# A change to a kernel

A Trainium2 kernel in raw Bass. Each change is traced through the code before it is run; then its result is given, and at the end why.

## The inputs

The reference program's inputs, by name, type and shape:

~~~text
x: float32 [4, 256, 128]
ctx_512: float32 [4, 1601, 64]
L0_attn_Wq: float32 [128, 256]
L0_attn_Wk: float32 [128, 256]
L0_attn_Wv: float32 [128, 256]
L0_attn_Wo: float32 [256, 128]
L0_xattn_Wk: float32 [128, 128]
L0_xattn_bk: float32 [128]
L0_xattn_Wq: float32 [128, 128]
L0_xattn_bq: float32 [128]
L0_xattn_Wv: float32 [128, 128]
L0_xattn_bv: float32 [128]
L0_xattn_Wck: float32 [64, 128]
L0_xattn_bck: float32 [128]
L0_xattn_Wcq: float32 [128, 128]
L0_xattn_bcq: float32 [128]
L0_xattn_Wcv: float32 [64, 128]
L0_xattn_bcv: float32 [128]
L0_xattn_Wp: float32 [128, 128]
L0_xattn_bp: float32 [128]
L0_ffn_gate_W: float32 [8, 128]
L0_ffn_W_gate: float32 [8, 512, 128]
L0_ffn_W_up: float32 [8, 512, 128]
L0_ffn_W_down: float32 [8, 128, 512]
L1_attn_w_qkv: float32 [3072, 128]
L1_attn_w_fproj: float32 [64, 32]
L1_attn_b_fproj: float32 [64]
L1_attn_w_out: float32 [128, 1024]
L1_attn_b_out: float32 [128]
L1_xattn_ln1_g: float32 [128]
L1_xattn_ln1_b: float32 [128]
L1_xattn_ln2_g: float32 [128]
L1_xattn_ln2_b: float32 [128]
L1_xattn_a1_wq: float32 [16, 128, 32]
L1_xattn_a1_wk: float32 [16, 128, 32]
L1_xattn_a1_wv: float32 [16, 128, 32]
L1_xattn_a1_li1_w: float32 [512, 128]
L1_xattn_a1_li1_b: float32 [128]
L1_xattn_a1_lnx_g: float32 [128]
L1_xattn_a1_lnx_b: float32 [128]
L1_xattn_a1_lny_g: float32 [128]
L1_xattn_a1_lny_b: float32 [128]
L1_xattn_a1_ln3_g: float32 [128]
L1_xattn_a1_ln3_b: float32 [128]
L1_xattn_a1_li2_w: float32 [128, 512]
L1_xattn_a1_li2_b: float32 [512]
L1_xattn_a1_li3_w: float32 [512, 128]
L1_xattn_a1_li3_b: float32 [128]
L1_xattn_a2_wq: float32 [16, 128, 32]
L1_xattn_a2_wk: float32 [16, 64, 32]
L1_xattn_a2_wv: float32 [16, 64, 32]
L1_xattn_a2_li1_w: float32 [512, 128]
L1_xattn_a2_li1_b: float32 [128]
L1_xattn_a2_lnx_g: float32 [128]
L1_xattn_a2_lnx_b: float32 [128]
L1_xattn_a2_lny_g: float32 [64]
L1_xattn_a2_lny_b: float32 [64]
L1_xattn_a2_ln3_g: float32 [128]
L1_xattn_a2_ln3_b: float32 [128]
L1_xattn_a2_li2_w: float32 [128, 512]
L1_xattn_a2_li2_b: float32 [512]
L1_xattn_a2_li3_w: float32 [512, 128]
L1_xattn_a2_li3_b: float32 [128]
L1_ffn_centroids: float32 [8, 128]
L1_ffn_ln_g: float32 [8, 128]
L1_ffn_ln_b: float32 [8, 128]
L1_ffn_w1: float32 [8, 512, 128]
L1_ffn_b1: float32 [8, 512]
L1_ffn_w2: float32 [8, 128, 512]
L1_ffn_b2: float32 [8, 128]
~~~

## The kernel

This version passes the check below. Parts that the changes do not touch are left out, as marked.

~~~python
import itertools
from contextlib import ExitStack
import numpy as np
import concourse.bass as bass
from concourse import mybir
F32 = mybir.dt.float32
BF16 = mybir.dt.bfloat16
ALU = mybir.AluOpType
ACT = mybir.ActivationFunctionType
AX = mybir.AxisListType
P = 128
B = 4
N = 256
C = 128
CC = 64
T_CTX = 1601
# ... lines 17 to 19 left out
H = 16
# ... lines 21 to 28 left out
EXP_LN = "natural_log_exp_and_others"
# ... lines 30 to 36 left out
        self.base = CREDIT
    def at(self, n):
        return n + self.base
# ... lines 40 to 43 left out
        self.sems = {}
def columns(widths):
    at, n = {}, 0
    for name, w in widths:
        at[name] = (n, w)
# ... lines 49 to 70 left out
def rounds(eng, end, n, body):
    assert end % n == 0 and end > n
    with eng.Fori(0, end // n) as i:
        for r in range(n):
            body(i * n + r, r)
def stage_setup(nc, k, ctx, d):
    def sb(name, shape, dt=F32):
        return ctx.enter_context(nc.sbuf_tensor(name, shape, dt))
    k.ps = ctx.enter_context(nc.psum_tensor("ps", [P, 8, 512], F32))
# ... lines 80 to 102 left out
        k.sems[name] = Sem(ctx, nc, name)
    sems = k.sems
# ... lines 105 to 118 left out
            f = sems["filled"]
# ... lines 120 to 142 left out
    sems["filled"].passed(16)
def stage_norm(nc, k, src, dst, gain=None, shift=None):
    vec, act = k.sems["vec"], k.sems["act"]
# ... lines 146 to 222 left out
class Scratch:
    def __init__(self, nc, name, D, T, which, exact=False, thin=False):
        self.D, self.T = D, T
# ... lines 226 to 228 left out
        self.R = D * self.spp
# ... lines 230 to 253 left out
        for ps, slot, n, part, rep in self.moves:
            i = tile[:, part:part + 1, :].broadcast_to([P, n, width]) if rep else tile[:, part:part + n, :]
            sp.dma_start(self.ap[ps, bass.ds(row0, P), slot:slot + n, col0:col0 + width], i).then_inc(sem.s, 16)
    def load_pairs(self, sp, sem, dst, s, G, low):
        R, D = self.R, self.D
# ... lines 259 to 267 left out
        for half in range(2):
            at = 64 * half
            sp.dma_start(dst[at:at + low, :, :], v[half][0:low]).then_inc(sem.s, 16)
            sp.dma_start(dst[at + low + 2:at + 2 + R, :, :], v[half][low:R]).then_inc(sem.s, 16)
    def load(self, sp, sem, dst, s, G):
        D, R = self.D, self.R
# ... lines 274 to 280 left out
        for ps in range(self.passes):
            v = self.ap[ps].rearrange("r s t -> (r s) t")[bass.ds(s * (G * R), G * R), :]
            sp.dma_start(dst[0:R, ps, :, :], v.rearrange("(g r) t -> r g t", g=G)).then_inc(sem.s, 16)
class Values:
    def __init__(self, nc, name, D, T):
        self.D, self.T = D, T
        self.DP = max(D, 32)
        self.G = P // self.DP
# ... lines 289 to 294 left out
LAG = 2
def stage_project(nc, k, name, heads, values):
    mm, read, act, vec, pool = (k.sems[n] for n in ("mm", "read", "act", "vec", "pool"))
# ... lines 298 to 303 left out
    before = []
# ... lines 305 to 307 left out
    if values:
        vsrc, vw, vbias, vals = values
        D, DP = vals.D, vals.DP
    with ExitStack() as ctx:
# ... lines 312 to 321 left out
        with nc.Block() as block:
# ... lines 323 to 333 left out
            def _(a):
                for u in range(U + LAG):
# ... lines 336 to 343 left out
                    if u >= LAG:
                        w_ = u - LAG
                        a.wait_ge(pool.s, pool.at(w_ + 1))
                        a.activation(part[:, w_ % RING, 1, :], rest[:, w_ % RING, :], ACT.Copy).then_inc(act.s, 1)
            @block.vector
            def _(v):
                for u in range(U + LAG):
# ... lines 351 to 354 left out
                    if u >= LAG:
                        w_ = u - LAG
                        v.wait_ge(act.s, act.at(seconds(w_, U)))
                        v.tensor_tensor(part[:, w_ % RING, 2, :], rest[:, w_ % RING, :], part[:, w_ % RING, 1, :],
                                        ALU.subtract).then_inc(vec.s, 1)
                for t in range(NV):
# ... lines 361 to 366 left out
                    else:
                        v.tensor_tensor(o, i, vbias.rearrange("p (h d) -> p h d", d=D), ALU.add).then_inc(read.s, 1)
# ... lines 369 to 399 left out
def stage_attention(nc, k, name, T, scale, mask, qs, ks, vals, out):
# ... lines 401 to 403 left out
    passes, R, G, DP = qs.passes, qs.R, vals.G, vals.DP
    paired = cross and passes == 1 and R == 48
    SR = 64 if fp32 else 32 if paired else 96
    NSH = 1 if fp32 else 2
    RS = R if fp32 or paired else SR
    KR = R + NSH
    GC = G // 2 if paired else G
    ident = k.ident if fp32 else k.identb
    NS = BH // G
    KT = KT_CTX if cross else 2
    NBUF = 4
    CW = 401
    if cross:
        slots = [(qt, g, 1, c) for g in range(G) for qt in range(2) for c in range(4)]
        if paired:
# ... lines 419 to 423 left out
        slots = [(qt, g, 2, 0) for qt in range(2) for g in range(0, G, 2)]
    groups = [[kt] for kt in range(KT)] if G == 4 else [[0, 1]]
    NG = len(groups)
    folded = DP > vals.D
# ... lines 428 to 445 stand in the diff
            return ctx.enter_context(nc.sbuf_tensor(name + "_" + n, shape, dtype))
        TOP = 64 + KR if paired else SR + NSH
        qb = sb("qb", [TOP, NBUF, passes, GC, N], dt)
        kflat = sb("kb", [TOP, NBUF * passes * GC * T], dt)
        kb = kflat[:, :].rearrange("p (n a g t) -> p n a g t", n=NBUF, a=passes, g=GC)
        qz = sb("qz", [TOP, NBUF, GC, N], dt) if paired else None
# ... lines 452 to 457 left out
        sums = sb("sums", [P, 2, 2 * N])
# ... lines 459 to 472 left out
        with nc.Block() as block:
            @block.sync
            def _(sp):
                def load_qk(s, buf):
                    if paired:
                        qs.load_pairs(sp, ops[buf], qz[:, buf, :, :], s, G, SR)
                        ks.load_pairs(sp, ops[buf], kb[:, buf, 0, :, :], s, G, SR)
                        qs.load_pairs(sp, ops[buf], qb[:, buf, 0, :, :], s, G, SR)
                        return
                    for dst, scr in ((qb, qs), (kb, ks)):
                        scr.load(sp, ops[buf], dst[:, buf, :, :, :], s, G)
                def load_values(s, vb):
                    v = vals.ap[bass.ds(s, 1), :, :].rearrange("s t c -> (s t) c")
                    n = (KT - 1) * P if cross else T
                    sp.dma_start(vs[:, vb, 0:n // P, :],
                                 v[0:n, :].rearrange("(k p) c -> p k c", p=P)).then_inc(arrived[vb].s, 16)
                    if cross:
                        sp.dma_start(vs[0:TAIL, vb, KT - 1, :], v[n:T, :]).then_inc(arrived[vb].s, 16)
                def load(s, buf, more=NBUF):
                    sp.wait_ge(probs_used.s, s * NG + probs_used.base)
                    if more > 2:
# ... lines 494 to 505 stand in the diff
            @block.tensor
            def _(pe):
                def score_slot(s, buf, j):
                    if j == 0:
                        pe.wait_ge(ops[buf].s, (s - buf) * (16 * NDMA // NBUF) + (16 * NDMA + ops[buf].base))
                    pe.wait_ge(scores_read.s, (s * NSL + (j - 1)) + scores_read.base)
                    if slots[j] is None:
                        spread_denominators(s, (buf + 1) % 2, buf * NSL + j)
                        return
                    qt, g0, ng, c = slots[j]
                    bank = k.ps[:, (buf * NSL + j) % 2, :]
# ... lines 517 to 541 left out
                def transposed_scores(s, buf, grp):
                    ring = (buf * NG + grp) % 2
                    if grp == 0:
                        pe.wait_ge(shift_in.s, (s + 1) + shift_in.base)
                    pe.wait_ge(exp_done.s, (s * NG + (grp - 1)) + exp_done.base)
# ... lines 547 to 565 left out
                def weigh(s, buf, grp, between=()):
                    ring = (buf * NG + grp) % 2
                    pe.wait_ge(exp_done.s, (s * NG + (grp + 1)) + exp_done.base)
                    if grp == 0:
                        pe.wait_ge(out_read.s, s + out_read.base)
                        pe.wait_ge(arrived[buf % 2].s,
                                   (s - buf % 2) * (8 * NVD) + (16 * NVD + arrived[buf % 2].base))
                    if mask == "after":
                        pe.wait_ge(masked.s, (s * NG + (grp + 1)) + masked.base)
                    for kt in groups[grp]:
                        rows = tile_rows(kt)
                        last = kt == KT - 1
                        for ones in (False,) if folded else (False, True):
                            for g in range(G):
# ... lines 580 to 583 left out
                                if ones or mask != "after":
                                    ins = pe.matmul(o[:, q0:N], w, pr, start=(kt == 0 and not ones), stop=last,
                                                    skip_group_check=True)
# ... lines 587 to 589 left out
                                if kt == 1:
                                    ins = pe.matmul(o[:, 0:P], w, pr[:, 0:P], start=False, stop=last,
                                                    skip_group_check=True)
# ... lines 593 to 595 left out
                    ins.then_inc(probs_used.s, 1)
                def spread_denominators(m, par, index):
                    pe.wait_ge(out_read.s, (m - 2) + out_read.base)
                    pe.matmul(k.ps[:, index % 2, 0:N], k.spread[:, :], sums[:, par, 0:N],
                              start=True, stop=True).then_inc(scores.s, 1)
                def last_denominators(s):
                    index = NS * NSL + (s - (NS - 2))
                    pe.wait_ge(scores_read.s, index - 1 + scores_read.base)
                    spread_denominators(s + 2, (s - 1) % 2, index)
                def step(s, buf, more=NBUF):
                    for grp in range(NG):
                        here = range(grp * NSL // NG, (grp + 1) * NSL // NG) if more > 1 else ()
                        n = len(here)
                        a_, b_ = (n, n) if NG == 1 else (max(0, n - 2), max(0, n - 1)) if cross else ((n + 1) // 2,) * 2
                        ahead, middle, beside = here[0:a_], here[a_:b_], here[b_:]
                        if NG == 1 and more > 0:
                            shift_rows(s + 1, buf + 1)
                        for j in ahead:
                            score_slot(s + 2, (buf + 2) % NBUF, j)
                        if grp < NG - 1:
                            transposed_scores(s, buf, grp + 1)
                        elif more > 0:
                            transposed_scores(s + 1, (buf + 1) % NBUF, 0)
                        for j in middle:
                            score_slot(s + 2, (buf + 2) % NBUF, j)
                        if NG > 1 and grp == 0 and more > 0:
                            shift_rows(s + 1, buf + 1)
# ... lines 623 to 630 stand in the diff
                shift_rows(0, 0)
                transposed_scores(0, 0, 0)
                rounds(pe, NS - NBUF, NBUF, step)
                for r in range(NBUF):
                    step(NS - NBUF + r, r, more=NBUF - 1 - r)
                if folded:
# ... lines 637 to 651 stand in the diff
                        if cross:
                            i, o = bank[:, 0:CW], mxp[:, qt * G + g0, c:c + 1]
                        else:
                            n = P if mask == "causal" and qt == 0 else N
# ... lines 656 to 663 stand in the diff
                        v.tensor_reduce(mx[:, buf % 2, :], mxp[:, :, :], AX.X, ALU.max).then_inc(vec.s, 1)
                        v.wait_ge(vec.s, s * VI + (1 + vec.base))
                    if fp32:
                        v.tensor_scalar(high, mx[:, buf % 2, :], -1.0, None, ALU.mult).then_inc(negmax.s, 1)
                    else:
                        v.tensor_scalar(high, mx[:, buf % 2, :], -1.0, None, ALU.mult).then_inc(vec.s, 1)
# ... lines 670 to 703 stand in the diff
                for r in range(NBUF):
                    both(NS - NBUF + r, r, more=(r < NBUF - 3))
            @block.scalar
            def _(a):
                def shift(s, buf):
                    a.wait_ge(shift_t.s, (s + 1) + shift_t.base)
                    for g in range(0, G, 2):
                        to = (qb[32 * g + SR:32 * g + SR + NSH, buf, 0, :, :] if paired
                              else qb[SR:SR + NSH, buf, 0, g:g + 2, :])
# ... lines 713 to 719 stand in the diff
                        n = G * P if mask == "causal" and grp == 1 else len(groups[grp]) * G * N
                        a.wait_ge(st_ready.s, (s * NG + (grp + 1)) + st_ready.base)
                        a.wait_ge(probs_used.s, (s * NG + (grp - 1)) + probs_used.base)
                        banks = k.ps[:, 2 + 2 * ring:4 + 2 * ring, :].rearrange("p a b -> p (a b)")
                        a.activation(prob[0:rows, ring, 0:n], banks[0:rows, 0:n], ACT.Exp,
# ... lines 725 to 746 stand in the diff
                    g_.memset(ones_of_k(64 + SR), ONES).then_inc(filled.s, 1)
                if RS == R and not paired:
                    g_.memset(kb[SR:SR + NSH, :, 0, :, :] if fp32 else ones_of_k(SR), 1.0 if fp32 else ONES).then_inc(
                        filled.s, 1)
                g_.wait_ge(filled.s, filled.at(NF))
                def masks(s, buf):
                    keep = k.keep_kq[:, :].unsqueeze(1).broadcast_to([P, G, P])
                    for kt in range(2):
                        ring = (buf * NG + kt) % 2
                        g_.wait_ge(exp_done.s, (s * NG + (kt + 1)) + exp_done.base)
                        g_.wait_ge(probs_used.s, (s * NG + (kt - 1)) + probs_used.base)
                        i = prob[:, ring, :].rearrange("p (g n) -> p g n", g=G)
# ... lines 759 to 765 stand in the diff
                    if mask == "after" and more:
                        masks(s + 1, (buf + 1) % NBUF)
                    divide(s, buf)
                if mask == "after":
                    masks(0, 0)
                rounds(g_, NS - NBUF, NBUF, both)
                for r in range(NBUF):
# ... lines 773 to 779 stand in the diff
def stage_long(nc, k, name, scale, qs, ks, vals, spare, out):
    NS, G, KT, NBUF, SLOTS, EARLY = BH // 4, 4, KT_CTX, 4, 16, 6
    SR, KR, LOADS = 32, 50, 36
    (scores, scores_read, negmax, shift_t, shift_in, st_ready, exp_done, probs_used, out_read, spread_t, logged, inverted,
     divided, vec, filled, vfilled, widened) = (k.sems[n] for n in (
         "scores", "scores_read", "negmax", "shift_t", "shift_in", "st_ready", "exp_done", "probs_used", "out_read", "mm2",
         "act", "inverted", "divided", "vec", "filled", "vfilled", "pool"))
# ... lines 787 to 801 left out
    with ExitStack() as ctx:
        def sb(n, shape, dtype=F32):
            return ctx.enter_context(nc.sbuf_tensor(name + "_" + n, shape, dtype))
        qb = sb("qb", [64 + KR, NBUF, 2, N], BF16)
        qz = sb("qz", [64 + KR, NBUF, 2, N], BF16)
        kflat = sb("kb", [64 + KR, NBUF * 2 * T_CTX], BF16)
        kb = kflat[:, :].rearrange("p (n g t) -> p n g t", n=NBUF, g=2)
# ... lines 809 to 813 left out
        sums = sb("sums", [P, 2, N])
# ... lines 815 to 818 left out
        with nc.Block() as block:
# ... lines 820 to 836 left out
            def _(g_):
                for r in (SR, 64 + SR):
                    g_.memset(qz[r:r + 2, 0, :, :], 0.0).then_inc(filled.s, 1)
                g_.memset(kflat[64 + SR:64 + SR + 2, 0:2 * T_CTX].bitcast(F32), ONES).then_inc(filled.s, 1)
                g_.wait_ge(filled.s, filled.at(3))
                g_.memset(vs[:, :, :, :], 1.0).then_inc(filled.s, 1)
                g_.wait_ge(filled.s, filled.at(4))
                def widen(s):
                    b, j = divmod(s, 4)
                    if s > 1:
                        g_.wait_ge(probs_used.s, probs_used.at((s - 1) * KT))
# ... lines 848 to 853 left out
                for r in (SR, 64 + SR):
                    g_.memset(qz[r:r + 2, 1:NBUF, :, :], 0.0).then_inc(filled.s, 1)
                g_.memset(kflat[64 + SR:64 + SR + 2, 2 * T_CTX:].bitcast(F32), ONES).then_inc(filled.s, 1)
                g_.wait_ge(filled.s, filled.at(7))
                for s in range(NS):
                    if s + 1 < NS:
                        widen(s + 1)
                    g_.wait_ge(inverted.s, inverted.at(s + 1))
                    g_.tensor_tensor(out[:, s * N:(s + 1) * N], sums[:, s % 2, :], inv[:, s % 2, :],
                                     ALU.mult).then_inc(divided.s, 1)
            @block.tensor
            def _(pe):
                def free(unit):
# ... lines 867 to 871 left out
                    elif kind == "shift":
                        pe.wait_ge(shift_in.s, shift_in.at(2 * n + 2))
                    else:
                        pe.wait_ge(logged.s, logged.at(n + 1))
                def plain_scores(i):
                    s, j = divmod(i, SLOTS)
                    gg, qt, c = j // 8, j // 4 % 2, j % 4
                    if i == SLOTS:
                        pe.wait_ge(filled.s, filled.at(7))
                        pe.wait_ge(vfilled.s, vfilled.at(2))
                    if j == 0:
                        pe.wait_ge(ops[s % NBUF].s, ops[s % NBUF].at(16 * LOADS * (s // NBUF + 1)))
                    if i > 1:
                        pe.wait_ge(scores_read.s, scores_read.at(i - 1))
# ... lines 886 to 900 left out
                def transposed_scores(n):
                    s, t = divmod(n, KT)
                    rows = tile_rows(t)
                    if t == 0:
                        pe.wait_ge(shift_in.s, shift_in.at(2 * s + 2))
# ... lines 906 to 915 left out
                def weigh(n):
# ... lines 917 to 919 left out
                    if t == 0:
                        pe.wait_ge(out_read.s, out_read.at(s))
# ... lines 922 to 926 left out
                    ins.then_inc(probs_used.s, 1)
                def denominators(s):
                    unit = ("spread", s, 0)
                    free(unit)
                    pe.wait_ge(out_read.s, out_read.at(s + 1))
                    pe.matmul(k.ps[:, bank(unit), 0:N], k.spread[:, :], sums[:, s % 2, :],
                              start=True, stop=True).then_inc(spread_t.s, 1)
                pe.wait_ge(filled.s, filled.at(3))
                pe.wait_ge(vfilled.s, vfilled.at(1))
# ... lines 936 to 977 left out
            def _(a):
# ... lines 979 to 986 left out
                def exponent(n, h):
# ... lines 988 to 991 left out
                    a.activation(prob[0:rows, n % 3, h, :], k.ps[0:rows, bank(("part", n, h)), :], ACT.Exp,
                                 scale=scale).then_inc(exp_done.s, 1)
                def results(s):
                    a.wait_ge(probs_used.s, probs_used.at((s + 1) * KT))
                    if s > 1:
                        a.wait_ge(divided.s, divided.at(s - 1))
                    a.activation(sums[:, s % 2, :], k.ps[:, 6, 0:N], ACT.Copy).then_inc(out_read.s, 1)
                def invert(s):
                    a.wait_ge(spread_t.s, spread_t.at(s + 1))
                    a.activation(lg[:, s % 2, :], k.ps[:, bank(("spread", s, 0)), 0:N], ACT.Ln).then_inc(logged.s, 1)
                    a.wait_ge(logged.s, logged.at(s + 1))
                    a.activation(inv[:, s % 2, :], lg[:, s % 2, :], ACT.Exp, scale=-1.0).then_inc(inverted.s, 1)
# ... lines 1004 to 1020 left out
    mm2, vec = k.sems["mm2"], k.sems["vec"]
# ... lines 1022 to 1050 left out
def stage_project_rotary(nc, k, w1, wf, q, kk, vv, spare):
    mm, mm2, act, vec, turn, pool = (k.sems[n] for n in ("mm", "mm2", "act", "vec", "read", "pool"))
# ... lines 1053 to 1058 left out
    with ExitStack() as ctx:
# ... lines 1060 to 1078 left out
        with nc.Block() as block:
# ... lines 1080 to 1131 left out
            def _(a):
                for n, (t, half) in enumerate(vunits):
                    a.wait_ge(mm2.s, mm2.at(n + 1))
                    a.activation(vv[:, t, half * 512:(half + 1) * 512], k.ps[:, 4 + n % 4, :],
                                 ACT.Copy).then_inc(act.s, 1)
# ... lines 1137 to 1142 left out
def stage_wide(nc, k, name, scale, q, kk, vv, spare, out):
    NS, D = B * 8, 64
    (scores, scores_read, negmax, shift_t, shift_in, st_ready, exp_done, probs_used, sums_used, out_read, logged, inverted,
     divided, added, vec) = (k.sems[n] for n in (
         "scores", "scores_read", "negmax", "shift_t", "shift_in", "st_ready", "exp_done", "probs_used", "mm2", "out_read",
         "act", "inverted", "divided", "pool", "vec"))
    with ExitStack() as ctx:
        def sb(n, shape, dtype=F32):
            return ctx.enter_context(nc.sbuf_tensor(name + "_" + n, shape, dtype))
# ... lines 1152 to 1158 stand in the diff
        inv = spare[:, 0:2 * N].rearrange("p (n c) -> p n c", n=2)
        def head(h):
            return slice(D * h, D * h + D)
        def at(s):
            return s // 8, s % 8
        with nc.Block() as block:
# ... lines 1165 to 1168 left out
            def _(v):
                v.memset(onesb[:, :], 1.0)
# ... lines 1171 to 1173 left out
        with nc.Block() as block:
            @block.tensor
            def _(pe):
                def plain_scores(s):
                    b, j = at(s)
                    if s > 0:
                        pe.wait_ge(scores_read.s, scores_read.at(2 * s))
# ... lines 1181 to 1186 left out
                def shift_rows(s):
                    pe.wait_ge(negmax.s, negmax.at(s + 1))
                    pe.wait_ge(shift_in.s, shift_in.at(s))
                    for qt in range(2):
                        for h in range(2):
                            ins = pe.matmul(k.ps[head(h), 7, qt * P:(qt + 1) * P], negm[:, s % 2, 2 * h + qt, :],
                                            k.identb[:, :], start=True, stop=True)
                    ins.then_inc(shift_t.s, 1)
                def transposed_scores(s):
                    b, j = at(s)
                    if s > 1:
                        pe.wait_ge(exp_done.s, exp_done.at(s - 1))
                    pe.wait_ge(shift_in.s, shift_in.at(s + 1))
                    for t in range(2):
# ... lines 1201 to 1210 stand in the diff
                    pe.wait_ge(exp_done.s, exp_done.at(s + 1))
                    pe.wait_ge(out_read.s, out_read.at(s))
                    for t in range(2):
                        for h in range(2):
                            ins = pe.matmul(k.ps[head(h), 6, 0:N], vv[:, 2 * b + t, j * P + h * D:j * P + (h + 1) * D],
                                            prob[:, s % 3, h, t, :], start=(t == 0), stop=(t == 1), skip_group_check=True)
                    ins.then_inc(probs_used.s, 1)
                    pe.wait_ge(added.s, added.at(s + 1))
                    for h in range(2):
                        ins = pe.matmul(k.ps[head(h), 6, N:2 * N], k.ones[:, 0:D], both[:, s % 2, h, :],
                                        start=False, stop=True, skip_group_check=True)
# ... lines 1222 to 1232 left out
            def _(v):
                for s in range(NS):
                    for h in range(2):
                        v.wait_ge(scores.s, scores.at(2 * s + h + 1))
                        v.tensor_reduce(mx[:, s % 2, 2 * h:2 * h + 2], k.ps[:, h, :].rearrange("p (q n) -> p q n", q=2),
                                        AX.X, ALU.max).then_inc(scores_read.s, 1)
                    v.wait_ge(scores_read.s, scores_read.at(2 * s + 2))
# ... lines 1240 to 1247 left out
            def _(a):
                def exponent(s):
                    a.wait_ge(st_ready.s, st_ready.at(s + 1))
                    if s > 2:
                        a.wait_ge(probs_used.s, probs_used.at(s - 2))
                        a.wait_ge(added.s, added.at(s - 2))
                    b0 = 2 + s % 2 * 2
                    a.activation(prob[:, s % 3, :, :, :].rearrange("p h t n -> p (h t n)"),
                                 k.ps[:, b0:b0 + 2, :].rearrange("p a b -> p (a b)"), ACT.Exp,
                                 scale=scale).then_inc(exp_done.s, 1)
                def shift(s):
# ... lines 1259 to 1265 stand in the diff
                        a.wait_ge(divided.s, divided.at(s - 1))
                    a.activation(sums[:, s % 2, N:2 * N], k.ps[:, 6, N:2 * N], ACT.Ln).then_inc(logged.s, 1)
                    a.activation(sums[:, s % 2, 0:N], k.ps[:, 6, 0:N], ACT.Copy).then_inc(out_read.s, 1)
                    a.wait_ge(logged.s, logged.at(s + 1))
                    a.activation(inv[:, s % 2, :], sums[:, s % 2, N:2 * N], ACT.Exp, scale=-1.0).then_inc(inverted.s, 1)
# ... lines 1271 to 1278 left out
            def _(g_):
# ... lines 1280 to 1285 left out
                def divide(s):
                    g_.wait_ge(inverted.s, inverted.at(s + 1))
                    g_.wait_ge(out_read.s, out_read.at(s + 1))
                    g_.tensor_tensor(out[:, s * N:(s + 1) * N], sums[:, s % 2, 0:N], inv[:, s % 2, :],
                                     ALU.mult).then_inc(divided.s, 1)
# ... lines 1291 to 1299 left out
def stage_project_resident(nc, k, units, vsrc, vw, vv):
    mm, act, vec = (k.sems[n] for n in ("mm", "act", "vec"))
# ... lines 1302 to 1305 left out
    with nc.Block() as block:
# ... lines 1307 to 1322 left out
        def _(a):
            for u in range(0, len(jobs), 2):
                a.wait_ge(mm.s, mm.at(u + 1))
                a.activation(place(u), k.ps[:, u % 8, :], ACT.Copy).then_inc(act.s, 1)
# ... lines 1327 to 1334 left out
def stage_narrow(nc, k, name, scale, q, kk, vv, out):
    NS, G, D = B * 4, 4, 32
    (scores, scores_read, negmax, shift_t, shift_in, st_ready, exp_done, probs_used, out_read, logged, inverted, divided,
     masked, vec) = (k.sems[n] for n in (
         "scores", "scores_read", "negmax", "shift_t", "shift_in", "st_ready", "exp_done", "probs_used", "out_read", "act",
         "inverted", "divided", "masked", "vec"))
    with ExitStack() as ctx:
        def sb(n, shape, dtype=F32):
            return ctx.enter_context(nc.sbuf_tensor(name + "_" + n, shape, dtype))
# ... lines 1344 to 1350 stand in the diff
        inv = sb("inv", [P, 2, N])
        def head(g):
            return slice(D * g, D * g + D)
        with nc.Block() as block:
            @block.gpsimd
# ... lines 1356 to 1358 left out
            def _(v):
                v.memset(onesb[:, :], 1.0)
            @block.scalar
            def _(a):
                a.preload_act_table_set(EXP_LN)
        with nc.Block() as block:
            @block.tensor
            def _(pe):
                def plain_scores(s, pair):
                    b, j = divmod(s, 4)
                    if s > 0 or pair > 0:
                        pe.wait_ge(scores_read.s, scores_read.at(2 * s + pair))
                    for qt in range(2):
                        for h in range(2):
                            g = 2 * pair + h
                            ins = pe.matmul(k.ps[:, h, qt * N:(qt + 1) * N], q[head(g), j, b * N + qt * P:b * N + (qt + 1) * P],
                                            kk[head(g), j, b * N:(b + 1) * N], start=True, stop=True)
                    ins.then_inc(scores.s, 1)
                def shift_rows(s):
                    pe.wait_ge(negmax.s, negmax.at(s + 1))
                    pe.wait_ge(shift_in.s, shift_in.at(s))
                    for qt in range(2):
                        for g in range(G):
                            ins = pe.matmul(k.ps[head(g), 7, qt * P:(qt + 1) * P], negm[:, s % 2, qt, g, :],
                                            k.identb[:, :], start=True, stop=True)
                    ins.then_inc(shift_t.s, 1)
                def transposed_scores(s):
                    b, j = divmod(s, 4)
                    pe.wait_ge(exp_done.s, exp_done.at(s))
                    pe.wait_ge(shift_in.s, shift_in.at(s + 1))
# ... lines 1389 to 1398 stand in the diff
                    pe.wait_ge(masked.s, masked.at(2 * s + 2))
                    pe.wait_ge(out_read.s, out_read.at(s))
                    for t in range(2):
                        for g in range(G):
                            w = vv[:, 2 * b + t, j * P + g * D:j * P + (g + 1) * D]
                            ins = pe.matmul(k.ps[head(g), 6, t * P:(t + 1) * P], w, pm[:, s % 2, t, g, :],
                                            start=(t == 0), stop=(t == 0), skip_group_check=True)
                    for g in range(G):
                        w = vv[:, 2 * b + 1, j * P + g * D:j * P + (g + 1) * D]
                        ins = pe.matmul(k.ps[head(g), 6, 0:P], w, prob[:, s % 2, g, 1, 0:P], start=False, stop=True,
                                        skip_group_check=True)
# ... lines 1410 to 1413 left out
                    ins.then_inc(probs_used.s, 1)
# ... lines 1415 to 1426 left out
            def _(v):
                def maxima(s, pair):
                    v.wait_ge(scores.s, scores.at(2 * s + pair + 1))
                    v.tensor_reduce(mx[:, s % 2, 2 * pair:2 * pair + 2, :],
                                    k.ps[:, 0:2, :].rearrange("p h (q n) -> p h q n", q=2), AX.X,
                                    ALU.max).then_inc(scores_read.s, 1)
                def split(s):
                    v.wait_ge(scores_read.s, scores_read.at(2 * s + 2))
# ... lines 1435 to 1442 left out
                def masks(s):
                    keep = k.keep_kq[:, :].unsqueeze(1).broadcast_to([P, G, P])
                    v.wait_ge(exp_done.s, exp_done.at(s + 1))
                    if s > 1:
                        v.wait_ge(probs_used.s, probs_used.at(s - 1))
                    for t in range(2):
                        v.tensor_tensor(pm[:, s % 2, t, :, :], prob[:, s % 2, :, t, t * P:(t + 1) * P], keep,
                                        ALU.mult).then_inc(masked.s, 1)
                def divide(s):
                    v.wait_ge(inverted.s, inverted.at(s + 1))
                    v.wait_ge(out_read.s, out_read.at(s + 1))
                    v.tensor_tensor(out[:, s * N:(s + 1) * N], sums[:, s % 2, 0:N], inv[:, s % 2, :],
                                    ALU.mult).then_inc(divided.s, 1)
                for s in range(-3, NS):
# ... lines 1457 to 1462 left out
                    if s + 3 < NS:
                        maxima(s + 3, 1)
# ... lines 1465 to 1467 left out
            def _(a):
                def exponent(s):
                    a.wait_ge(st_ready.s, st_ready.at(s + 1))
                    if s > 1:
                        a.wait_ge(probs_used.s, probs_used.at(s - 1))
                    a.activation(prob[:, s % 2, :, :, :].rearrange("p g t n -> p g (t n)"), k.ps[:, 2:6, :], ACT.Exp,
                                 scale=scale).then_inc(exp_done.s, 1)
                def shift(s):
# ... lines 1476 to 1482 stand in the diff
                        a.wait_ge(divided.s, divided.at(s - 1))
                    a.activation(sums[:, s % 2, N:2 * N], k.ps[:, 6, N:2 * N], ACT.Ln).then_inc(logged.s, 1)
                    a.activation(sums[:, s % 2, 0:N], k.ps[:, 6, 0:N], ACT.Copy).then_inc(out_read.s, 1)
                    a.wait_ge(logged.s, logged.at(s + 1))
                    a.activation(inv[:, s % 2, :], sums[:, s % 2, N:2 * N], ACT.Exp, scale=-1.0).then_inc(inverted.s, 1)
# ... lines 1488 to 1494 left out
    for s_, n_ in ((scores, 2 * NS), (scores_read, 2 * NS), (negmax, NS), (shift_t, NS), (shift_in, NS), (st_ready, NS),
# ... lines 1496 to 1521 left out
        self.index = {slot: n for n, slot in enumerate(self.reads)}
# ... lines 1523 to 1531 left out
class ContextRows:
    def __init__(self, nc, k, ctx, ctx_rows, cT):
        def sb(n, shape, dtype=F32):
            return ctx.enter_context(nc.sbuf_tensor("c1_" + n, shape, dtype))
        self.k, self.source, self.cT = k, ctx_rows, cT
        self.loaded, self.cleared, self.turned, self.kept, self.vec, self.act = (
            k.sems[n] for n in ("rows_in", "rows_cleared", "rows_turned", "rows_kept", "rows_vec", "rows_act"))
# ... lines 1539 to 1553 left out
    def moments(self, v, n):
        b, step = divmod(n, 6)
# ... lines 1556 to 1574 left out
    def roots(self, a):
        a.wait_ge(self.vec.s, self.vec.at(6 * B))
        a.activation(self.lg[:, :, :], self.var[:, :, :], ACT.Ln, bias=self.k.eps[:, 0:1]).then_inc(self.act.s, 1)
        a.wait_ge(self.act.s, self.act.at(1))
        a.activation(self.rs[:, :, :], self.lg[:, :, :], ACT.Exp, scale=-0.5).then_inc(self.act.s, 1)
    def scaled(self, v, n):
# ... lines 1581 to 1583 left out
        v.tensor_tensor(self.both[:, b % 2, :, half * CC:(half + 1) * CC], self.rows[:, b, :, :],
                        self.rs[:, b, :].unsqueeze(2).broadcast_to([P, KT_CTX, CC]), ALU.mult).then_inc(self.vec.s, 1)
# ... lines 1586 to 1606 left out
def stage_cross(nc, k, name, scale, cT, wk, wv, srcT, wq, q, qh, ql, both, out):
    NS = B * 4
    G = 4
    W = KT_CTX * P
    turns = Turns(NS, KT_CTX)
    (scores, scores_read, made, taken, negmax, st_ready, exp_done, probs_used, out_read, logged, inverted, divided,
     split, vec, added, asked, copied, parted, stored, first, first_read) = (k.sems[n] for n in (
# ... lines 1614 to 1632 left out
    with ExitStack() as ctx:
        def sb(n, shape, dtype=F32):
            return ctx.enter_context(nc.sbuf_tensor(name + "_" + n, shape, dtype))
# ... lines 1636 to 1638 left out
        kb = sb("kb", [96, 2, G, T_CTX], BF16)
        qb = sb("qb", [96, 2, G, N], BF16)
        vs = sb("vs", [P, 3, KT_CTX, P])
        prob = sb("prob", [P, 3, G, 512])
        onesb = sb("onesb", [P, P], BF16)
        shiftT = sb("shiftT", [P, 2, 2 * N], BF16)
# ... lines 1645 to 1647 left out
        sums = k.xT[:, :].rearrange("p (n c) -> p n c", n=2)
# ... lines 1649 to 1660 left out
        with nc.Block() as block:
            @block.tensor
            def _(pe):
# ... lines 1664 to 1709 left out
                def transposed_scores(s, p):
# ... lines 1711 to 1717 left out
                    for t in ts:
                        rows = tile_rows(t)
                        for g in range(G):
                            r = slice(32 * g, 32 * g + 32)
                            pe.matmul(k.ps[0:rows, 2 + g, (t % 2) * N:(t % 2 + 1) * N],
                                      k32[r, s % 4, t * P:t * P + rows], q[r, part(s), cols], start=(t == ts[0]), stop=False,
                                      skip_group_check=True)
# ... lines 1725 to 1837 left out
            def _(a):
                def exponent(s, p):
# ... lines 1840 to 1848 left out
                    a.activation(prob[0:rows, n % 3, :, 0:w], k.ps[0:rows, 2:6, 0:w], ACT.Exp,
                                 scale=scale).then_inc(exp_done.s, 1)
# ... lines 1851 to 1977 left out
def stage_context(nc, k, name, wk, wv, kbias, vbias, scratch, vals, cT, pitch):
    D, HD = scratch.D, H * scratch.D
# ... lines 1980 to 1989 left out
    kmm, vmm, act, vec, pool, read = (k.sems[n] for n in ("mm", "mm2", "act", "vec", "pool", "read"))
# ... lines 1991 to 1993 left out
        def sb(n, shape, dtype=F32):
            return ctx.enter_context(nc.sbuf_tensor(name + "_" + n, shape, dtype))
# ... lines 1996 to 2080 left out
    mm, vec = k.sems["mm"], k.sems["vec"]
# ... lines 2082 to 2095 left out
    mm, vec, act = k.sems["mm"], k.sems["vec"], k.sems["act"]
    REST = SINK_ITERS - 1
    with ExitStack() as ctx:
        def sb(n, shape):
            return ctx.enter_context(nc.sbuf_tensor("sink_" + n, shape, F32))
# ... lines 2101 to 2180 left out
    vec = k.sems["vec"]
    with ExitStack() as ctx:
        def sb(n, shape):
            return ctx.enter_context(nc.sbuf_tensor(name + "_" + n, shape, F32))
# ... lines 2185 to 2216 left out
    mm, mm2, read, act, vec = (k.sems[n] for n in ("mm", "mm2", "read", "act", "vec"))
# ... lines 2218 to 2227 left out
        def sb(n, shape, dtype=F32):
            return ctx.enter_context(nc.sbuf_tensor(name + "_" + n, shape, dtype))
# ... lines 2230 to 2382 left out
    mm, mm2, act, vec = (k.sems[n] for n in ("mm", "mm2", "act", "vec"))
# ... lines 2384 to 2431 left out
    vec, act = k.sems["vec"], k.sems["act"]
# ... lines 2433 to 2689 left out
~~~

## The check

Each version is built for the chip and then run in the instruction-level simulator with its race detector on. The run must end, and the outputs must be finite and agree with the reference within bounds. A version can fail by a data race, a semaphore race, a deadlock, NaN or inf, wrong values, a read of memory that it has not written, or a refusal by the build. The simulator fills memory that was never written with NaN and refuses most reads of bytes that still belong to an earlier tile.

## Change 1, to the kernel above

~~~diff
--- before.py
+++ after.py
@@ -428,18 +428,17 @@
     if folded:
         slots.insert((len(slots) + 1) // NG - 1, None)
     NSL = len(slots)
-    PIECES = 2 if NSL == 2 else 4
     (scores, scores_read, negmax, shift_t, shift_in, st_ready, exp_done, probs_used, out_read,
-     masked, vec, filled, divided, inverted) = (k.sems[n] for n in (
+     masked, vec, filled, divided, inverted, logged) = (k.sems[n] for n in (
          "scores", "scores_read", "negmax", "shift_t", "shift_in", "st_ready", "exp_done", "probs_used",
-         "out_read", "masked", "vec", "filled", "divided", "inverted"))
+         "out_read", "masked", "vec", "filled", "divided", "inverted", "act"))
     ops = [k.sems["ops%d" % n] for n in range(NBUF)]
     arrived = [k.sems["values%d" % n] for n in range(2)]
     NDMA = 12 if paired else qs.loads + ks.loads
     NVD = 2 if cross else 1
     VI = cross + (not fp32)
-    NF = (3 if paired else 2 if RS > R else 1) + folded
-    NVF = 1 if paired else 3 if RS > R else 0
+    NF = (3 if paired else 2 * NBUF if RS > R else 1) + folded
+    NVF = 1 if paired else 2 * NBUF + 1 if RS > R else 0
     vfilled = k.sems["vfilled"]
     with ExitStack() as ctx:
         def sb(n, shape, dtype=F32):
@@ -494,12 +493,15 @@
                         load_qk(s + 3, (buf + 3) % NBUF)
                     if more > 0:
                         load_values(s + 1, (buf + 1) % 2)
+                for r in range(3):
+                    if RS > R:
+                        sp.wait_ge(filled.s, filled.at(folded + 2 * r + 2))
+                        sp.wait_ge(vfilled.s, vfilled.at(2 * r + 3))
+                    load_qk(r, r)
+                load_values(0, 0)
                 if RS > R:
                     sp.wait_ge(filled.s, filled.at(NF))
                     sp.wait_ge(vfilled.s, vfilled.at(NVF))
-                for r in range(3):
-                    load_qk(r, r)
-                load_values(0, 0)
                 rounds(sp, NS - NBUF, NBUF, load)
                 for r in range(NBUF):
                     load(NS - NBUF + r, r, more=NBUF - 1 - r)
@@ -623,8 +625,8 @@
                         weigh(s, buf, grp, beside)
                         if folded and grp == 0 and more <= 1:
                             last_denominators(NS - 1 - more)
-                pe.wait_ge(filled.s, filled.at(NF))
-                pe.wait_ge(vfilled.s, vfilled.at(NVF))
+                pe.wait_ge(filled.s, filled.at(min(NF, folded + 2)))
+                pe.wait_ge(vfilled.s, vfilled.at(min(NVF, 3)))
                 for r in range(2):
                     for j in range(NSL):
                         score_slot(r, r, j)
@@ -637,15 +639,13 @@
                     last_denominators(NS)
             @block.vector
             def _(v):
-                def maxima(s, buf, between=None):
+                def maxima(s, buf):
                     v.wait_ge(negmax.s, (s - 1) + negmax.base)
-                    held = 0
                     for j, slot in enumerate(slots):
                         v.wait_ge(scores.s, (s * NSL + (j + 1)) + scores.base)
                         bank = k.ps[:, (buf * NSL + j) % 2, :]
                         if slot is None:
                             v.tensor_copy(sums[:, (buf + 1) % 2, N:2 * N], bank[:, 0:N]).then_inc(scores_read.s, 1)
-                            held = j + 1
                             v.wait_ge(scores_read.s, (s * NSL + (j + 1)) + scores_read.base)
                             continue
                         qt, g0, ng, c = slot
@@ -656,8 +656,6 @@
                             i = bank[:, 0:ng * n].rearrange("p (g n) -> p g n", g=ng)
                             o = mx[:, buf % 2, qt * G + g0:qt * G + g0 + ng]
                         v.tensor_reduce(o, i, AX.X, ALU.max).then_inc(scores_read.s, 1)
-                        if between and held <= j < PIECES + held and (held or not folded):
-                            between(j - held)
                     v.wait_ge(scores_read.s, (s + 1) * NSL + scores_read.base)
                     high = negm[:, buf % 2, :, 0]
                     if cross:
@@ -670,34 +668,20 @@
                         v.wait_ge(vec.s, s * VI + (VI + vec.base))
                         v.scalar_tensor_tensor(out=negm[:, buf % 2, :, 1], in0=mx[:, buf % 2, :], scalar=-1.0, in1=high,
                                                op0=ALU.mult, op1=ALU.subtract).then_inc(negmax.s, 1)
-                    for piece in range(NSL - held, PIECES):
-                        if between:
-                            between(piece)
-                def invert(s, buf, piece):
-                    if piece == 0 and not folded:
-                        v.wait_ge(out_read.s, (s + 1) + out_read.base)
-                    w_ = N // PIECES
-                    d_ = sums[:, buf % 2, N + piece * w_:N + (piece + 1) * w_]
-                    ins = v.reciprocal(d_, d_)
-                    if piece == PIECES - 1:
-                        ins.then_inc(inverted.s, 1)
                 def both(s, buf, more=True):
                     if more:
-                        maxima(s + 3, (buf + 3) % NBUF, lambda piece: invert(s, buf, piece))
+                        maxima(s + 3, (buf + 3) % NBUF)
                     else:
                         if folded:
                             index = NS * NSL + (buf - (NBUF - 3))
                             v.wait_ge(scores.s, index + 1 + scores.base)
                             v.tensor_copy(sums[:, buf % 2, N:2 * N],
                                           k.ps[:, index % 2, 0:N]).then_inc(scores_read.s, 1)
-                            v.wait_ge(scores_read.s, index + 1 + scores_read.base)
-                        for piece in range(PIECES):
-                            invert(s, buf, piece)
                 if RS > R:
-                    for r in (32, 64):
-                        v.memset(kb[r:r + 32, :, :, :, :], 0.0).then_inc(vfilled.s, 1)
-                if RS > R or paired:
                     v.memset(ones_of_k(SR), ONES).then_inc(vfilled.s, 1)
+                    for buf in range(NBUF):
+                        for r in (32, 64):
+                            v.memset(kb[r:r + 32, buf, :, :, :], 0.0).then_inc(vfilled.s, 1)
                 for r in range(3):
                     maxima(r, r)
                 rounds(v, NS - NBUF, NBUF, both)
@@ -713,7 +697,13 @@
                         ins = a.activation(to.rearrange("p g n -> p (g n)"),
                                            k.ps[16 * g:16 * g + NSH, 7, 0:2 * N], ACT.Copy)
                     ins.then_inc(shift_in.s, 1)
-                def step(s, buf, more=True):
+                def invert(s, buf, copied):
+                    a.wait_ge(scores_read.s, copied + scores_read.base)
+                    d_ = sums[:, buf % 2, N:2 * N]
+                    a.activation(d_, d_, ACT.Ln).then_inc(logged.s, 1)
+                    a.wait_ge(logged.s, (s + 2) + logged.base)
+                    a.activation(d_, d_, ACT.Exp, scale=-1.0).then_inc(inverted.s, 1)
+                def step(s, buf, copied, more=True):
                     for grp in range(NG):
                         ring = (buf * NG + grp) % 2
                         rows = tile_rows(groups[grp][-1])
@@ -725,22 +715,29 @@
                                      scale=scale).then_inc(exp_done.s, 1)
                         if grp == min(1, NG - 1) and more:
                             shift(s + 1, (buf + 1) % NBUF)
+                    invert(s - 1, buf + 1, copied)
                     a.wait_ge(divided.s, (s - 1) + divided.base)
                     a.wait_ge(probs_used.s, (s + 1) * NG + probs_used.base)
                     n = N if folded else 2 * N
                     a.activation(sums[:, buf % 2, 0:n], k.ps[:, 6, 0:n], ACT.Copy).then_inc(out_read.s, 1)
+                a.preload_act_table_set(EXP_LN)
+                a.wait_ge(filled.s, filled.at(1))
                 shift(0, 0)
-                rounds(a, NS - NBUF, NBUF, step)
+                rounds(a, NS - NBUF, NBUF, lambda s, buf: step(s, buf, s * NSL + (2 * NSL + 2)))
                 for r in range(NBUF):
-                    step(NS - NBUF + r, r, more=(r < NBUF - 1))
+                    g = NS - NBUF + r - 1
+                    step(g + 1, r, (g + 3) * NSL + 2 if g + 3 < NS else NS * NSL + (g - (NS - 3)) + 1, more=(r < NBUF - 1))
+                invert(NS - 1, NS - 1, NS * NSL + 3)
             @block.gpsimd
             def _(g_):
                 if folded:
-                    g_.memset(sums[:, :, 0:N], 0.0).then_inc(filled.s, 1)
+                    g_.memset(sums[:, :, :], 1.0).then_inc(filled.s, 1)
                     g_.wait_ge(filled.s, filled.at(1))
                 if RS > R:
-                    for r in (32, 64):
-                        g_.memset(qb[r:r + 32, :, :, :, :], 0.0).then_inc(filled.s, 1)
+                    for buf in range(NBUF):
+                        for r in (32, 64):
+                            g_.memset(qb[r:r + 32, buf, :, :, :], 0.0).then_inc(filled.s, 1)
+                        g_.wait_ge(filled.s, filled.at(folded + 2 * buf + 2))
                 if paired:
                     for r in (SR, 64 + SR):
                         g_.memset(qz[r:r + NSH, :, :, :], 0.0).then_inc(filled.s, 1)
@@ -759,7 +756,7 @@
                         g_.tensor_tensor(pm[:, ring, kt, :, :], i[:, :, kt * P:(kt + 1) * P], keep,
                                          ALU.mult).then_inc(masked.s, 1)
                 def divide(s, buf):
-                    g_.wait_ge(inverted.s, (s + 1) + inverted.base)
+                    g_.wait_ge(inverted.s, (s + 2) + inverted.base)
                     g_.tensor_tensor(out[:, bass.ds(s * N, N)], sums[:, buf % 2, 0:N], sums[:, buf % 2, N:2 * N],
                                      ALU.mult).then_inc(divided.s, 1)
                 def both(s, buf, more=True):
@@ -773,7 +770,7 @@
                     both(NS - NBUF + r, r, more=(r < NBUF - 1))
     for s_, n_ in [(scores, NS * NSL + 3 * folded), (scores_read, NS * NSL + 3 * folded), (negmax, NS),
                    (shift_t, NS), (shift_in, NS), (st_ready, NS * NG), (exp_done, NS * NG),
-                   (probs_used, NS * NG), (out_read, NS), (divided, NS), (inverted, NS),
+                   (probs_used, NS * NG), (out_read, NS), (divided, NS), (inverted, NS + 1), (logged, NS + 1),
                    (masked, NS * NG if mask == "after" else 0), (vec, VI * NS), (filled, NF), (vfilled, NVF)] \
             + [(o, NS // NBUF * 16 * NDMA) for o in ops] + [(o, NS // 2 * 16 * NVD) for o in arrived]:
         s_.passed(n_)
@@ -1152,7 +1149,7 @@
         prob = spare[:, 2 * N:14 * N].rearrange("p (s h t n) -> p s h t n", s=3, h=2, t=2)
         both = spare[:, 14 * N:18 * N].rearrange("p (s h n) -> p s h n", s=2, h=2)
         onesb = sb("onesb", [P, P], BF16)
-        shiftT = sb("shiftT", [P, 2, N], BF16)
+        shiftT = sb("shiftT", [P, 2, 2 * N], BF16)
         negm = sb("negm", [P, 2, 4, D], BF16)
         mx = sb("mx", [P, 2, 4])
         sums = k.xT[:, :].rearrange("p (n c) -> p n c", n=2)
@@ -1201,10 +1198,10 @@
                         for h in range(2):
                             pe.matmul(k.ps[:, 2 + s % 2 * 2 + h, t * N:(t + 1) * N],
                                       kk[head(h), j, b * N + t * P:b * N + (t + 1) * P], q[head(h), j, b * N:(b + 1) * N],
-                                      start=True, stop=False)
-                        for h in range(2):
-                            ins = pe.matmul(k.ps[:, 2 + s % 2 * 2 + h, t * N:(t + 1) * N], onesb[head(h), :],
-                                            shiftT[head(h), s % 2, :], start=False, stop=True)
+                                      start=(t == 0), stop=False, skip_group_check=True)
+                    for h in range(2):
+                        ins = pe.matmul(k.ps[:, 2 + s % 2 * 2 + h, :], onesb[head(h), :], shiftT[head(h), s % 2, :],
+                                        start=False, stop=True, skip_group_check=True)
                     ins.then_inc(st_ready.s, 1)
                 def weigh(s):
                     b, j = at(s)
@@ -1259,7 +1256,8 @@
                     a.wait_ge(shift_t.s, shift_t.at(s + 1))
                     if s > 1:
                         a.wait_ge(st_ready.s, st_ready.at(s - 1))
-                    a.activation(shiftT[:, s % 2, :], k.ps[:, 7, 0:N], ACT.Copy).then_inc(shift_in.s, 1)
+                    a.activation(shiftT[:, s % 2, :].rearrange("p (t n) -> p t n", t=2),
+                                 k.ps[:, 7, 0:N].unsqueeze(1).broadcast_to([P, 2, N]), ACT.Copy).then_inc(shift_in.s, 1)
                 def results(s):
                     a.wait_ge(sums_used.s, sums_used.at(s + 1))
                     if s > 1:
@@ -1344,7 +1342,7 @@
         prob = sb("prob", [P, 2, G, 2, N])
         pm = sb("pm", [P, 2, 2, G, P])
         onesb = sb("onesb", [P, P], BF16)
-        shiftT = sb("shiftT", [P, 2, N], BF16)
+        shiftT = sb("shiftT", [P, 2, 2 * N], BF16)
         negm = sb("negm", [P, 2, 2, G, D], BF16)
         mx = sb("mx", [P, 2, G, 2])
         sums = sb("sums", [P, 2, 2 * N])
@@ -1389,10 +1387,10 @@
                     for t in range(2):
                         for g in range(G):
                             pe.matmul(k.ps[:, 2 + g, t * N:(t + 1) * N], kk[head(g), j, b * N + t * P:b * N + (t + 1) * P],
-                                      q[head(g), j, b * N:(b + 1) * N], start=True, stop=False)
-                        for g in range(G):
-                            ins = pe.matmul(k.ps[:, 2 + g, t * N:(t + 1) * N], onesb[D * g:D * g + 2, :],
-                                            shiftT[D * g:D * g + 2, s % 2, :], start=False, stop=True)
+                                      q[head(g), j, b * N:(b + 1) * N], start=(t == 0), stop=False, skip_group_check=True)
+                    for g in range(G):
+                        ins = pe.matmul(k.ps[:, 2 + g, :], onesb[D * g:D * g + 2, :], shiftT[D * g:D * g + 2, s % 2, :],
+                                        start=False, stop=True, skip_group_check=True)
                     ins.then_inc(st_ready.s, 1)
                 def weigh(s):
                     b, j = divmod(s, 4)
@@ -1476,7 +1474,8 @@
                     a.wait_ge(shift_t.s, shift_t.at(s + 1))
                     if s > 1:
                         a.wait_ge(st_ready.s, st_ready.at(s - 1))
-                    a.activation(shiftT[:, s % 2, :], k.ps[:, 7, 0:N], ACT.Copy).then_inc(shift_in.s, 1)
+                    a.activation(shiftT[:, s % 2, :].rearrange("p (t n) -> p t n", t=2),
+                                 k.ps[:, 7, 0:N].unsqueeze(1).broadcast_to([P, 2, N]), ACT.Copy).then_inc(shift_in.s, 1)
                 def results(s):
                     a.wait_ge(probs_used.s, probs_used.at(s + 1))
                     if s > 1:
~~~

### Trace

1. The hunks in order.
   - stage_attention names: PIECES goes, `logged` (semaphore "act") comes, NF and NVF become 2*NBUF+folded and 2*NBUF+1 where RS > R.
   - sync: per-buffer waits before the first three loads.
   - tensor: lower initial waits.
   - vector: reciprocal pieces removed, memsets split per buffer.
   - scalar: `invert` with Ln and Exp added, table preload, wait on `filled`.
   - gpsimd: `sums` set to 1.0 throughout, `qb` memsets per buffer, divide waits one later.
   - `passed` totals for `inverted` and `logged`.
   - stage_wide and stage_narrow: `shiftT` doubled, one 512-column shift matmul per bank, scalar copy with a broadcast.

2. Fill counts for RS > R and folded. NF = 9, NVF = 9. GpSimd: `sums` gives 1, then two memsets per buffer: 3, 5, 7, 9. Vector: `ones_of_k(SR)` gives 1, then 3, 5, 7, 9. Sync for r = 0 waits filled 0+1+2 = 3 and vfilled 3, for r = 1 5 and 5, for r = 2 7 and 7; then 9 and 9 before the loop loads buffer 3. Each load into rows 0:R overlaps only the memset rows of its own buffer, already counted.

3. Could the tensor engine read an uncleared buffer after waiting only for 3 and 3? Buffer 0 is covered by the 3s. For buffer 1, `score_slot` at j == 0 waits on `ops[buf]`, whose DMAs the sync engine issued after 5 and 5. The ones row is the first vfilled increment. The chain closes it.

4. Which branches does the vector hunk now serve? `if RS > R or paired:` became only `if RS > R:`, and RS = R when paired. With paired, NVF is 1 and `pe.wait_ge(vfilled.s, vfilled.at(min(NVF, 3)))` would wait for an increment that the printed vector code never makes. Likewise an unfolded call would reach `invert(-1, ...)` with `sums[:, 1, N:2N]` unwritten. Whether either is called is decided in lines left out. stage_long, with its own pair rows (SR 32, KR 50, `qz`), occupies the role of the paired cross case; stage_wide and stage_narrow take D = 64 and 32, which are the unfolded sizes. The printed lines therefore show no live call of either kind, but this stays a risk.

5. Folded self-attention: G = 4, NG = 2, three slots plus None at (3+1)//2 - 1 = 1, so NSL = 4. The None slot of unit m is complete at scores_read m*4+2. Step s waits `s * NSL + (2 * NSL + 2)` = (s+2)*4+2, the None slot of unit s+2. That slot spreads parity (s+3) % 2 after out_read s, hence unit s-1. `invert(s - 1, buf + 1, copied)` uses the same parity. The index agrees.

6. First trip, s = 0: `invert(-1, 1, 10)`. Who wrote the bytes? None slots of units 0, 1, 2 spread `sums` parity 1, 0, 1, all 1.0 from GpSimd, and vector copies the result to N:2N. PE waited filled 3 first, so the memset is before the matmul and the copy. Ln then sees spread of ones instead of zeros; the result is not divided into any output. logged reaches 1, inverted 1. `divide(0)` waits inverted 2, which step 1 gives. No stray match.

7. Overwrites. The copy of unit m into N:2N follows PE's wait out_read m-2, so scalar finished step m-3, which had waited divided m-4, meaning divide(m-5) is over: the previous user of that parity. For m = 4 the prior user is invert(-1), in step 0, before step 1's copy on scalar, which the Trainium skill's PSUM page describes as a strict FIFO queue. Numerators: step s writes 0:N of its parity after `divided` s-1, and after `invert` for unit s-1 waited on the None slot of s+2, so the spread of unit s-2 is read out. For s = 0 the unit 1 spread, which reads parity 0, is also past. Closed.

8. Deadlock? Scalar in step s now waits for a slot that PE issues in step s, group 0: `here` = range(0, 2), `beside` = slot 1, inside or next to `weigh(s, 0)`. That needs exp_done s*2+1, earlier on scalar, and out_read s, from step s-1. The shift wait before invert needs shift_rows(s+1), before that weigh. Vector reaches maxima(s+2) without any scalar wait, since its out_read wait left with the reciprocal. Sync loads of unit s+2 happen at load(s-1), which needs probs_used (s-1)*2. No cycle.

9. Tail, NS a multiple of 4. r = 0: g = NS-5, copied (NS-2)*4+2. r = 1: (NS-1)*4+2. r = 2: NS*4+1; r = 3: NS*4+2; final NS*4+3. last_denominators runs in steps NS-2, NS-1 and after, with indices NS*4+0, 1, 2 and parities of NS-3, NS-2, NS-1. Vector copies for buf 1, 2, 3 match. Final `invert(NS - 1, NS - 1, ...)` waits for a spread that itself waited out_read NS. Increments: NS+1 on logged and inverted, as in `passed`.

10. In-place Ln then Exp: Exp waits logged s+2, the count this Ln makes. Divide reads after inverted, whose Exp followed the spread of the same unit, so the numerator copy is also ordered. Ln and Exp share the set named in EXP_LN, as the Trainium skill's ScalarE page states for that set.

11. Wide and narrow. t = 0 writes columns 0:256 with start, t = 1 writes 256:512 without, then a 512-column shift adds. The Trainium skill's PSUM page says first_mm clears the whole 2 KiB bank over the quadrants written; 128 output partitions are all four quadrants, so t = 1 finds clear bits and overwrites, and the last matmul adds on set bits. Each bank belongs to one h or g, so no two row tiles share a bank. 512 fp32 is exactly one bank, and 512 moving columns are within the limit.

12. `shiftT` [P, 2, 512] bf16 is 2 KiB per partition, 1 KiB more. The scalar copy reads `k.ps[:, 7, 0:N]` twice by a zero step and writes both halves, so every column the matmul reads is written. Its overwrite waits st_ready s-1, carried by the last shift matmul of unit s-2. Closed.

13. The riskiest new access is the Ln on `sums[:, 1, N:2N]` for unit -1; the memset to 1.0 together with the None-slot copy of unit 2 closes it. The only unresolved concern is step 4, a paired or unfolded call not shown to exist. The forecast is a pass.

Verdict before the run: it passes the check (chance of passing: 77 in 100).

### Result

The version passed the check.

## Why change 1 passed

A near version deadlocked:

~~~text
DeadlockException: Deadlock detected!
simulate(): machine quiescent with 9 timeline(s) still parked — deadlock:
  Core 0: PE waits for PL, PL waits for ACT, ACT waits for PE.
  The program has branches, so an instruction said to be still to come may never run.
  Core 0: PE is stuck at I-621 (EventSemaphore, just before kernel.py:529): filled (Sem101) is 34 and must be >= 35. PL I-3819 (Memset, kernel.py:734) would add 1, but comes 70 instructions after I-24706, where PL is stuck; 31 more instructions would add to it.
[cut]
~~~

From that version to this one:

~~~diff
--- before.py
+++ after.py
@@ -626,6 +626,6 @@
                         if folded and grp == 0 and more <= 1:
                             last_denominators(NS - 1 - more)
-                pe.wait_ge(filled.s, filled.at(folded + 2))
-                pe.wait_ge(vfilled.s, vfilled.at(3))
+                pe.wait_ge(filled.s, filled.at(min(NF, folded + 2)))
+                pe.wait_ge(vfilled.s, vfilled.at(min(NVF, 3)))
                 for r in range(2):
                     for j in range(NSL):
~~~

The easiest place to break was the tensor engine's early start. The change lets it begin after one cleared buffer, which is `folded + 2` on `filled` and 3 on `vfilled`, but only calls with `RS > R` make that many of both. A call with `RS == R` and not `paired` has `NF = 1 + folded` and `NVF = 0`. There `min(NF, folded + 2)` gives `1 + folded` and `min(NVF, 3)` gives 0, so both waits can be met.

The near version waits for the bare `folded + 2`. Its message shows exactly that shortfall: PE is stuck because `filled` "is 34 and must be >= 35". The blocked call never makes the missing increment. The Pool memset that the message names, I-3819 at line 734, is the `sums` memset that opens a folded call; here it belongs to a later call, 70 instructions after I-24706, where Pool is stuck. Pool waits for ACT and ACT waits for PE. A paired call has `NF = 3 + folded` and would meet this wait, so the blocked call is the `RS == R` kind. Its bare `vfilled.at(3)` against `NVF = 0` would likely hang next; not run.

The rule comes from the code and the message: a wait must not exceed the increments made before it.

On a chip. No chip run of this version is shown, and a pass in the simulator leaves that open.

The trace in hindsight. No step decided the real risk. Steps 2 and 3 count fills only for `RS > R`, and step 4 quotes `min(NVF, 3)` only for a paired call. The `RS == R`, unpaired call, where `min` matters, is never counted.

Step 6's "PE waited filled 3 first" is false for that call: folded, its wait is `min(2, 3)` = 2. The ordering survives, because the `sums` memset is increment 1.

Step 4 rested on left-out call sites and a guess about stage_long. The pass settles its doubts: a paired call would have waited for a `vfilled` increment that is not made, and an unfolded one would have read unwritten `sums`. Step 8's "No cycle" skipped the opening waits, though it holds here. Its reason that vector's `out_read` wait "left with the reciprocal" does not apply to the folded call it traces: that wait ran only under `if piece == 0 and not folded`. The counts in steps 7, 11 and 12 recount correctly.

To carry over. When a change lowers a start-up wait from the full fill count to a partial one in a stage with several configurations, compute the increments made in each configuration, and check that the wait there never exceeds them.
